# A change to a kernel

A Trainium2 kernel in raw Bass. Each change is traced through the code before it is run; then its result is given, and at the end why.

## The inputs

The reference program's inputs, by name, type and shape:

~~~text
L0_attn_x: float32 [8, 512, 256]
L0_attn_w_qkv: float32 [256, 768]
L0_attn_w_out: float32 [256, 256]
L0_attn_decay_param: float32 [16]
L0_ffn_router_w: float32 [32, 256]
L0_ffn_router_b: float32 [32]
L0_ffn_gate_w: float32 [32, 192, 256]
L0_ffn_up_w: float32 [32, 192, 256]
L0_ffn_down_w: float32 [32, 256, 192]
L0_ffn_shared_gate_w: float32 [192, 256]
L0_ffn_shared_up_w: float32 [192, 256]
L0_ffn_shared_down_w: float32 [256, 192]
~~~

## The kernel

This version passes the check below. Parts that the changes do not touch are left out, as marked.

~~~python
import concourse.bass as bass
from concourse import mybir
from contextlib import ExitStack
def moe_block(nc, x, w_qkv, w_out, decay_param, router_w, router_b, w_early, w_late, out):
    f32, f16, i32, u32 = mybir.dt.float32, mybir.dt.float16, mybir.dt.int32, mybir.dt.uint32
    ALU = mybir.AluOpType
    ACT = mybir.ActivationFunctionType
    AX = mybir.AxisListType
    P = 128
    NB, S, H = x.shape
    T = NB * S
    NT = T // P
    TS = S // P
    HC = H // P
    HEADS = decay_param.shape[0]
    D = H // HEADS
    E = router_w.shape[0]
    I = (w_early.shape[2] - 3 * H + HC * P) // (2 * HC)
    K = 4
# ... lines 20 to 25 left out
    EW = GUW + DNW
    NE = E + 1
    PREP = 3
    EARLY = PREP * NB
# ... lines 30 to 41 left out
    xv = x.rearrange("b (j p) h -> b p j h", p=P)
    ctx = ExitStack()
    with ctx:
# ... lines 45 to 48 left out
        def sem(name):
            return ctx.enter_context(nc.semaphore(name))
# ... lines 51 to 62 left out
        W = sb("W", [P, NE * EW], f16)
# ... lines 64 to 78 left out
        wout_sb = carve(HC * H).rearrange("p (c n) -> p c n", c=HC)
        kv = [carve(S) for _ in range(HC)]
        kphi = [carve(S) for _ in range(HC)]
        qks = [carve(S) for _ in range(HC)]
        qphi = [carve(S) for _ in range(HC)]
        ksum = [carve(S) for _ in range(HC)]
        kvsum = [carve(S) for _ in range(HC)]
# ... lines 86 to 90 left out
        head_sums = carve(P // D)
        minus16 = carve(P // 2).bitcast(f16)
# ... lines 93 to 95 left out
        wqkv_in = W[:, (EARLY - PREP) * EW:(EARLY - PREP) * EW + 2 * HC * 3 * H].bitcast(f32).rearrange("p (c n) -> p c n", c=HC)
# ... lines 97 to 102 left out
        x_sb = [carve(TS * H).rearrange("p (j h) -> p j h", j=TS) for _ in range(2)]
        x1_sb = carve(TS * H).rearrange("p (j h) -> p j h", j=TS)
        xT2 = [carve(H).bitcast(f16).rearrange("p (s c t) -> p s c t", s=2, c=HC) for _ in range(2)]
# ... lines 106 to 109 left out
        stage = [[carve(PART_AT[p + 1] - PART_AT[p]) for p in range(PARTS)] for _ in range(STAGES)]
# ... lines 111 to 115 left out
        ended = [carve(E) for _ in range(2)]
# ... lines 117 to 120 left out
        y_sb = [carve(H) for _ in range(ROUND)]
        xg_words = [carve(ROW // 2) for _ in range(XG)]
        xg = [words.bitcast(f16) for words in xg_words]
        xT = [carve(H).bitcast(f16).rearrange("p (s c t) -> p s c t", s=2, c=HC) for _ in range(2)]
        gate = carve(I)
        act32 = [carve(I) for _ in range(2)]
        halves = [words.bitcast(f16) for words in (half_word, carve(I))]
        aT = [carve(3 * P // 2).bitcast(f16).rearrange("p (n t) -> p n t", n=3) for _ in range(2)]
        sums = [[W[:, 2 * H * TS * (ACCS * b + n):2 * H * TS * (ACCS * b + n + 1)].bitcast(f32).rearrange("p (j h) -> p j h", j=TS)
                 for n in range(ACCS)] for b in range(NB)]
        ident32 = sb("ident32", [P, P], f32)
        ident16 = sb("ident16", [P, P], f16)
        decay_in = sb("decay_in", [HEADS, 1], f32)
        decay = sb("decay", [P, HC], f32)
        rb = sb("rb", [P, E], f32)
        rwT = sb("rwT", [P, HC, 2, E], f16)
# ... lines 137 to 143 left out
        before = sb("before", [P, P], f16)
# ... lines 145 to 151 left out
        picks = sb("picks", [P, TS * K * E], f16)
# ... lines 153 to 168 left out
        stats = [sb(f"stats{n}", [P, TS, 6], f32) for n in range(2)]
        mv = [sb(f"mv{n}", [P, TS, 2], f32) for n in range(2)]
        vare = [sb(f"vare{n}", [P, TS], f32) for n in range(2)]
        rstd = [sb(f"rstd{n}", [P, TS], f32) for n in range(2)]
        headsel = x1_sb[0:HEADS, 1, :]
        ones_row = x1_sb[0:1, 2, 0:P]
        rw_nat = x1_sb[0:E, 0, :]
        rb_row = x1_sb[0:1, 3, 0:E]
        psT = [ps(f"psT{n}", [P, 512]) for n in range(3)]
        psK = ps("psK", [P, S])
        psQ = ps("psQ", [P, S])
        psV = ps("psV", [P, S])
        psD = ps("psD", [P, 2, S])
        psX = [psT[0][:, 0:H].bitcast(f16), psT[1][:, 0:H].bitcast(f16)]
        psG = [psK, psQ]
        psN = [psK, psQ]
        psO = psT[2][:, 3 * P // 2:]
        psA = [bank[:, 0:3 * P // 2].bitcast(f16) for bank in (psV, psT[2])]
        psY = [psD[:, 0, 0:H], psD[:, 1, 0:H]]
        consts_loaded = sem("consts_loaded")
# ... lines 189 to 194 stand in the diff
        x1_stored = sem("x1_stored")
        xrow_stored = sem("xrow_stored")
        setup_pool = sem("setup_pool")
        consts_made = sem("consts_made")
        setup_mm = sem("setup_mm")
        setup_act = sem("setup_act")
        setup_dve = sem("setup_dve")
        ln_stats = [sem(f"ln_stats{n}") for n in range(2)]
        ln_aggr = [sem(f"ln_aggr{n}") for n in range(2)]
        ln_vare = [sem(f"ln_vare{n}") for n in range(2)]
        ln_rstd = [sem(f"ln_rstd{n}") for n in range(2)]
        ln_less, ln_shift = sem("ln_less"), sem("ln_shift")
        ln_words_made = sem("ln_words_made")
        xn_ready = sem("xn_ready")
        xn_transposed = sem("xn_transposed")
        xnT_hi, xn_less, xnT_ready = sem("xnT_hi"), sem("xn_less"), sem("xnT_ready")
        k_ready, q_ready, v_ready = sem("k_ready"), sem("q_ready"), sem("v_ready")
        k_acted, q_acted = sem("k_acted"), sem("q_acted")
        kphi_done, kv_done, ksum_done = sem("kphi_done"), sem("kv_done"), sem("ksum_done")
        qphi_done, kvsum_done = sem("qphi_done"), sem("kvsum_done")
# ... lines 215 to 234 left out
        ids_made, route_made = sem("ids_made"), sem("route_made")
# ... lines 236 to 245 left out
        late_loaded = [[sem(f"late_loaded{n}_{p}") for p in range(PARTS)] for n in range(STAGES)]
# ... lines 247 to 273 left out
        class Step:
            def __init__(self, b):
                self.b = b
                self.past, self.before, self.now, self.after = 2 <= b, 1 <= b <= NB, b < NB, b < NB - 1
# ... lines 278 to 287 left out
        def bank_of(kind, n):
            return psT[BANK[kind, n]]
        def rank_bank(b):
            return psV if b < NB - 2 else bank_of("rank", 0)
# ... lines 292 to 299 left out
        def wait_bank(eng, kind, n, b):
            at = [use[0:2] for use in BANK_ORDER].index((kind, n))
# ... lines 302 to 316 left out
        WS = 256.0
        QKV_ORDER = (1, 0, 2)
        @block.sync
        def _(sp):
            row_at = [[sp.alloc_register(f"row_at{half}_{n}") for n in range(BATCH)] for half in range(2)]
            row_of = [0] * TILES
            def rows_of(batch):
                sp.load(row_at[batch % 2], row_i[0:1, BATCH * batch:BATCH * (batch + 1)])
                for n, r in enumerate(row_at[batch % 2][0:ROUTED - BATCH * batch]):
                    row_of[NT + BATCH * batch + n] = sp.snap(r, min_val=0, max_val=E * CAP - P)
            def load_late(n, p):
                if n >= STAGES:
                    sp.wait_ge(late_lo, PARTS * (n - STAGES) + p + 1)
                sp.dma_start(stage[n % STAGES][p], w_late[n][:, PART_AT[p]:PART_AT[p + 1]]).then_inc(late_loaded[n % STAGES][p], 16)
            def load_tile(t):
                c = t % XG
                if t >= XG:
                    sp.wait_ge(x_turned, t - XG + 1)
                    if routed_tile(t - XG):
                        sp.wait_ge(share_picked, t - XG - NT + 1)
                if shared_tile(t):
                    sp.dma_start(xg_words[c][:, 0:H], xrow_tiles[t][:, 0:H]).then_inc(xg_loaded[c], 16)
                else:
                    if t == NT:
                        for j in range(NT - LISTS, NT):
                            sp.wait_ge(*listed(j))
                        sp.wait_ge(pads_listed, 16 * E)
# ... lines 344 to 351 stand in the diff
            sp.wait_ge(zeros_made, 1)
            for b in range(NB):
                sp.dma_start(acc_v[2][b], row_words).then_inc(zeros_stored, 16)
            sp.dma_start(acc[2][T:T + P], row_words[:, 0]).then_inc(zeros_stored, 16)
            def store_payload(b):
                sp.wait_ge(ids_made, b + 1)
                sp.wait_ge(share_done, b + 1)
                sp.dma_start(xrow_v[b][:, :, H:ROW // 2], payload).then_inc(pay_stored, 16)
            FIRST = XG
            def load_list(j):
                if j >= LISTS:
                    sp.wait_ge(*listed(j - LISTS))
                if j == 0:
                    sp.wait_ge(pad_stored, 16)
                sp.wait_ge(xrow_stored, 16 * (j // TS + 1))
                sp.wait_ge(pay_stored, 16 * (j // TS + 1))
                sp.dma_start(list_row[j % LISTS][:, :], xrow_tiles[j]).then_inc(list_loaded[j % LISTS], 16)
            def step(st):
                b = st.b
                if b >= 3:
                    for j in range(FETCHED[b], FETCHED[b] + 2):
# ... lines 373 to 376 left out
                if st.after:
# ... lines 378 to 390 left out
                if st.after:
# ... lines 392 to 396 left out
                if st.now:
                    if not st.before:
                        sp.wait_ge(setup_mm, 1)
                    else:
                        sp.wait_ge(x1_stored, 16 * b)
                    sp.dma_start(x1_sb, xv[b]).then_inc(residual_loaded, 16)
# ... lines 403 to 449 left out
        def _(pool):
            nc.gpsimd.memset(ident32[:, :], 0.0).then_inc(setup_pool, 1)
            nc.gpsimd.memset(row_words, 0.0).then_inc(zeros_made, 1)
            nc.gpsimd.memset(headsel, 0.0).then_inc(setup_pool, 1)
            nc.gpsimd.memset(ones_row, 1.0).then_inc(consts_made, 1)
            nc.gpsimd.memset(mhalf[:, :], -0.5).then_inc(consts_made, 1)
            pool.wait_ge(setup_pool, 2)
            nc.gpsimd.affine_select(out=ident32[:, :], in_=ident32[:, :], compare_op=ALU.not_equal, fill=1.0,
                                    base=0, pattern=[[-1, P]], channel_multiplier=1).then_inc(consts_made, 1)
            hv = headsel.rearrange("p (h d) -> p h d", d=D)
            nc.gpsimd.affine_select(out=hv, in_=hv, compare_op=ALU.not_equal, fill=1.0,
                                    base=0, pattern=[[-1, HEADS], [0, D]], channel_multiplier=1).then_inc(consts_made, 1)
            pool.wait_ge(consts_made, 4)
            nc.gpsimd.tensor_copy(ident16[:, :], ident32[:, :]).then_inc(consts_made, 1)
# ... lines 464 to 466 left out
            nc.gpsimd.memset(payload, 0.0).then_inc(route_made, 1)
            nc.gpsimd.memset(one16[:, :], 1.0).then_inc(route_made, 1)
            nc.gpsimd.memset(one[:, :], 1.0).then_inc(route_made, 1)
            nc.gpsimd.memset(seen[0][:, :, :], 1 / TS).then_inc(route_made, 1)
            pool.wait_ge(setup_pool, 5)
            nc.gpsimd.tensor_copy(iota_e[:, :], iota_i).then_inc(route_made, 1)
            nc.gpsimd.tensor_copy(row[:, :], tiles_i[:, 0:2]).then_inc(route_made, 1)
            nc.gpsimd.affine_select(out=before[:, :], in_=before[:, :], compare_op=ALU.is_ge, fill=0.0,
                                    base=-1, pattern=[[1, P]], channel_multiplier=-1).then_inc(route_made, 1)
# ... lines 476 to 506 left out
            def step(st):
# ... lines 508 to 511 left out
                if st.after:
# ... lines 513 to 521 left out
                if b >= 3:
                    list_some(5, 12)
                if st.now:
                    kv_sum_product(b, 0)
                    kv_sum_product(b, 1)
                list_some(12 if b >= 3 else 0, 20)
            root(0, 0)
            steps(step)
            number_rows(NB - 1)
            list_rows(LIST_FROM[NB + 1], K * NT, paced=True)
            pool.wait_ge(x1_stored, 16 * NB)
            pool.wait_ge(dump_stored, 16 * 2)
            pool.wait_ge(zeros_stored, 16 * (NB + 1))
            for t in range(NT - ROUND, NT):
                pool.wait_ge(*y_sent(t))
            for t in range(NT, TILES):
                pool.wait_ge(token_copied, t - NT + 1)
                pool.wait_ge(y_done, t + 1)
                if t - ACCS >= NT:
                    pool.wait_ge(*y_sent(t - ACCS))
                nc.gpsimd.indirect_dma_start(acc[t % ACCS][:, :], bass.IndirectOffsetOnAxis(ap=token[:, (t - NT) % DEEP:(t - NT) % DEEP + 1], axis=0),
# ... lines 543 to 548 stand in the diff
            act.dma_start(wout_sb, w_out.rearrange("(c p) n -> p c n", p=P)).then_inc(wout_loaded, 16)
            def norm_in(b):
                act.wait_ge(ln_shift, b + 1)
                if b >= 1:
# ... lines 553 to 571 stand in the diff
                if a_tile(t):
                    act.wait_ge(gu_ready, t + 1)
                    if t >= 1:
                        act.wait_ge(a_done, t)
                    nc.scalar.activation(gate, psG[t % 2][:, 0:I], ACT.Silu, scale=1 / WS).then_inc(silu_done, 1)
                if a_tile(t - 1):
                    u = (t - 1) % 2
                    act.wait_ge(a_turned, t)
                    nc.scalar.activation(aT[u].rearrange("p n t -> p (n t)"), psA[u], ACT.Copy).then_inc(aT_done, 1)
                if a_tile(t):
                    act.wait_ge(a_done, t + 1)
                    nc.scalar.activation(halves[t % 2][:, 0:I], act32[t % 2], ACT.Copy).then_inc(a_hi_done, 1)
                if a_tile(t - 2):
                    if t == 2:
                        act.wait_ge(xrow_stored, 16 * NB)
                    act.wait_ge(y_ready, t - 1)
                    if t - 2 >= ROUND:
                        act.wait_ge(*y_sent(t - 2 - ROUND))
                    if routed_tile(t - 2):
                        act.wait_ge(share_picked, t - 2 - NT + 1)
                        nc.scalar.activation(y_sb[(t - 2) % ROUND], psY[t % 2], ACT.Copy, scale=share[:, (t - 2 - NT) % DEEP:(t - 2 - NT) % DEEP + 1]).then_inc(y_done, 1)
                    else:
                        nc.scalar.activation(y_sb[(t - 2) % ROUND], psY[t % 2], ACT.Copy, scale=1 / WS).then_inc(y_done, 1)
                if late_part(t):
                    if t == 2:
                        act.wait_ge(proj_ready, 2 * NB)
                        act.wait_ge(attn_done, HC * NB)
                        act.wait_ge(split_done, 2 * NB)
                    late_high(*late_part(t))
            def late_high(n, p):
                act.wait_ge(late_loaded[n % STAGES][p], 16 * (n // STAGES + 1))
                hi, _, _ = w_halves(EARLY + n, p)
                nc.scalar.activation(hi, stage[n % STAGES][p], ACT.Copy, scale=WS).then_inc(late_hi, 1)
# ... lines 605 to 614 stand in the diff
                act.wait_ge(xn_less, HC * b + c + 1)
                nc.scalar.activation(xnT[:, 1, c, :], psN[c][:, :], ACT.Copy, scale=WS).then_inc(xnT_ready, 1)
            def rows_hi(b, h):
                act.wait_ge(xn2_ready, TS * b + 2 * h + 2)
                nc.scalar.activation(rows[:, 2 * h:2 * h + 2, 0:H], xn2[:, 2 * h:2 * h + 2], ACT.Copy).then_inc(hi_done, 1)
            def prep_high(b, n):
                act.wait_ge(prep_transposed, 9 * b + n + 1)
                dst, _, width = w_halves(PREP * b + n // 3, n % 3)
                nc.scalar.activation(dst, bank_of("prep", n)[:, 0:width], ACT.Copy, scale=WS).then_inc(prep_hi, 1)
            def prep_low(b, n):
                act.wait_ge(prep_less, 9 * b + n + 1)
                _, dst, width = w_halves(PREP * b + n // 3, n % 3)
                nc.scalar.activation(dst, bank_of("prep", n)[:, 0:width], ACT.Copy, scale=WS).then_inc(prep_lo, 1)
            def k_parts(b, c):
                act.wait_ge(k_ready, HC * b + c + 1)
                if b >= 1:
                    act.wait_ge(kvsum_done, HC * (b - 1) + c + 1)
                nc.scalar.activation(kv[c], psK[:, :], ACT.Exp, scale=1 / (WS * WS))
                nc.scalar.activation(kphi[c], psK[:, :], ACT.Relu, scale=1 / (WS * WS)).then_inc(k_acted, 1)
            def q_parts(b, c):
                act.wait_ge(q_ready, HC * b + c + 1)
                if b >= 1:
                    act.wait_ge(qkv_done, HC * (b - 1) + c + 1)
                nc.scalar.activation(qks[c], psQ[:, :], ACT.Exp, scale=1 / (WS * WS))
                nc.scalar.activation(qphi[c], psQ[:, :], ACT.Relu, scale=1 / (WS * WS)).then_inc(q_acted, 1)
            def spread_reciprocals(b):
                act.wait_ge(den_inverted, b + 1)
                if b >= 1:
                    act.wait_ge(split_done, 2 * b)
                nc.scalar.activation(attn_words.rearrange("p (n d) -> p n d", d=D), rden[:, :].unsqueeze(2).to_broadcast([P, TS * HEADS, D]), ACT.Copy).then_inc(rden_spread, 1)
            def xT2_out(b, j):
                act.wait_ge(xn2_transposed, TS * b + j + 1)
                if TS * b + j >= 2:
                    act.wait_ge(logits_ready, TS * b + j - 1)
                nc.scalar.activation(xT2[j % 2].rearrange("p s c t -> p (s c t)"),
                                     bank_of("xn2", j)[:, 0:H].bitcast(f16), ACT.Copy).then_inc(xT2_ready, 1)
            def step(st):
# ... lines 652 to 657 stand in the diff
                    spread_reciprocals(b - 1)
                    prep_high(b - 1, 8)
                if st.now:
                    prep_high(b, 0)
                if st.before:
                    prep_low(b - 1, 7)
                    prep_low(b - 1, 8)
                if st.now:
                    prep_low(b, 0)
                    prep_high(b, 1)
                    prep_high(b, 2)
                if st.after:
                    norm_in(b + 1)
                if b + 2 < NB:
                    act.wait_ge(xn_ready, TS * (b + 1))
                    act.dma_start(x_sb[b % 2], xv[b + 2]).then_inc(x_loaded[b % 2], 16)
                if st.now:
                    prep_low(b, 1)
                    q_parts(b, 0)
                    prep_low(b, 2)
                    prep_high(b, 3)
# ... lines 679 to 687 left out
                        for p in range(PARTS):
                            late_high(n, p)
                if st.before:
                    if b == 1:
                        act.wait_ge(zeros_stored, 16 * (NB + 1))
                    else:
                        act.wait_ge(xrow_stored, 16 * (b - 1))
                    rows_hi(b - 1, 0)
                    rows_hi(b - 1, 1)
                if st.after:
                    xn_out_high(b + 1)
                if st.now:
                    prep_low(b, 4)
                    prep_low(b, 5)
                if st.after:
                    xn_out_low(b + 1, 0)
                if st.now:
                    prep_high(b, 6)
                if st.after:
                    xn_out_low(b + 1, 1)
# ... lines 708 to 716 stand in the diff
        @block.vector
# ... lines 718 to 723 stand in the diff
                    nc.vector.bn_aggr(mv[n][:, j], stats[n][:, j]).then_inc(ln_aggr[n], 1)
            def norm_vare(n, b):
                if n == 0 and b >= 1:
                    dve.wait_ge(ln_shift, b)
                wait_apart(dve, ln_aggr[n], TS * b + TS, 2 + n)
                nc.vector.tensor_tensor(vare[n][:, :], mv[n][:, :, 1], eps_words[:, :], ALU.add).then_inc(ln_vare[n], 1)
            def norm_less(b):
                if b >= 1:
# ... lines 732 to 747 stand in the diff
            nc.vector.tensor_tensor(rwT[:, :, 1, :], psD[:, 0, 0:HC * E].rearrange("p (c e) -> p c e", c=HC),
                                    rwT[:, :, 0, :], ALU.subtract).then_inc(setup_dve, 1)
            dve.wait_ge(setup_dve, 2)
            nc.vector.memset(logits[:, :, :], 0.0).then_inc(logits_done, 1)
            nc.vector.reciprocal(decay[:, :], decay[:, :]).then_inc(setup_dve, 1)
            dve.wait_ge(setup_dve, 3)
            def norm(n, dst, src, b, done):
                dve.wait_ge(ln_rstd[n], b + 1)
                for j in range(TS):
                    nc.vector.tensor_scalar(dst[:, j], src[:, j], mv[n][:, j, 0:1], rstd[n][:, j:j + 1],
                                            ALU.subtract, ALU.mult).then_inc(done, 1)
            def add_logits(b):
                dve.wait_ge(logits_ready, TS * (b + 1))
                nc.vector.tensor_tensor(logits[:, :, :], psD[:, 1, 0:TS * E].rearrange("p (j e) -> p j e", e=E),
                                        rb[:, :].unsqueeze(1).to_broadcast([P, TS, E]), ALU.add).then_inc(logits_done, 1)
            def clip(b):
                dve.wait_ge(den_ready, b + 1)
                nc.vector.tensor_scalar(rden[:, :], psD[:, 0, 0:TS * HEADS], DEN_EPS, None, ALU.max).then_inc(den_clipped, 1)
            def invert(b):
                dve.wait_ge(den_clipped, b + 1)
# ... lines 768 to 776 left out
            def split_rows(b):
                for h in range(2):
                    part = slice(2 * h, 2 * h + 2)
# ... lines 780 to 788 left out
            def k_sum(b, c):
                n = HC * b + c
                dve.wait_ge(kphi_done, n + 1)
                nc.vector.tensor_tensor_scan(ksum[c], decay[:, c:c + 1].to_broadcast([P, S]), kphi[c], 0.0, ALU.mult, ALU.add).then_inc(ksum_done, 1)
            def k_times_v(b, c):
                dve.wait_ge(v_ready, HC * b + c + 1)
                dve.wait_ge(kphi_done, HC * b + c + 1)
                if not (isinstance(b, int) and b == 0):
                    dve.wait_ge(attn_done, HC * b)
                nc.vector.tensor_tensor(kv[c], psV[:, :], kphi[c], ALU.mult).then_inc(kv_done, 1)
            def kv_sum(b, c):
                dve.wait_ge(kv_done, HC * b + c + 1)
                nc.vector.tensor_tensor_scan(kvsum[c], decay[:, c:c + 1].to_broadcast([P, S]), kv[c], 0.0, ALU.mult, ALU.add).then_inc(kvsum_done, 1)
            def attend(b, c):
                if c == 0:
                    dve.wait_ge(rden_turned, b + 1)
                    dve.wait_ge(qkv_done, HC * (b + 1))
                nc.vector.tensor_tensor(attnT[:, c, :], kvsum[c], psD[:, c, :], ALU.mult).then_inc(attn_done, 1)
            def add_residual(b, h):
                if h == 0:
                    dve.wait_ge(residual_loaded, 16 * (b + 1))
                dve.wait_ge(proj_ready, 2 * b + h + 1)
                nc.vector.tensor_tensor(x1_sb[:, 2 * h:2 * h + 2], psD[:, h, :].rearrange("p (j h) -> p j h", h=H),
# ... lines 812 to 823 stand in the diff
                if st.before and st.now:
                    attend(b - 1, 0)
                    attend(b - 1, 1)
                if st.past:
                    largest_at(b - 2)
                if st.now:
# ... lines 830 to 836 stand in the diff
                if b == NB:
                    attend(b - 1, 0)
                    attend(b - 1, 1)
                if st.past:
                    count_rows(b - 2)
                if st.before:
                    add_residual(b - 1, 0)
                    add_residual(b - 1, 1)
                    dve.wait_ge(x1_done, 2 * b)
                    norm_stats(1, x1_sb, b - 1)
                if st.now:
                    phi_q(b, 0)
                    dve.wait_ge(ksum_done, HC * b + 1)
                    dve.wait_ge(qphi_done, HC * b + 1)
                    nc.vector.tensor_tensor(qks[0], qphi[0], ksum[0], ALU.mult).then_inc(qks_done, 1)
                if st.before:
                    norm_vare(1, b - 1)
                if st.past:
                    rank_picks(b - 2)
                if b == NB:
                    place(b - 2)
# ... lines 858 to 910 left out
            picks_v = picks[:, :].rearrange("p (j k e) -> p j k e", j=TS, k=K)
            ranked = picks[:, :].bitcast(mybir.dt.int16)
# ... lines 913 to 920 left out
            def place(b):
# ... lines 922 to 928 left out
                v.scalar_tensor_tensor(shares, shares, SCALE / WS, share_sum[:, :].unsqueeze(2).to_broadcast([P, TS, K]),
                                       ALU.mult, ALU.mult).then_inc(share_done, 1)
            def count_tiles():
                v = nc.vector
                dve.wait_ge(counts_ready, 1)
                v.tensor_copy(counts[:, :], psD[:, 0, 0:E]).then_inc(counts_kept, 1)
# ... lines 935 to 976 left out
            def dve_tile(t):
# ... lines 978 to 983 left out
                if a_tile(t):
                    dve.wait_ge(silu_done, t + 1)
                    nc.vector.scalar_tensor_tensor(act32[t % 2], psG[t % 2][:, I:GU], 1 / WS, gate, ALU.mult, ALU.mult).then_inc(a_done, 1)
# ... lines 987 to 1000 left out
                    late_low(*late_part(t - 1))
                if a_tile(t):
                    dve.wait_ge(a_hi_done, t + 1)
                    both = halves[t % 2]
                    nc.vector.tensor_tensor(both[:, I:2 * P], act32[t % 2][:, P:I], both[:, P:I], ALU.subtract).then_inc(a_split, 1)
                    nc.vector.tensor_tensor(both[:, 2 * P:3 * P], act32[t % 2][:, 0:P], both[:, 0:P], ALU.subtract).then_inc(a_split, 1)
                if t == 7:
                    tables_out()
            def late_low(n, p):
                dve.wait_ge(late_hi, PARTS * n + p + 1)
                hi, lo, _ = w_halves(EARLY + n, p)
                nc.vector.scalar_tensor_tensor(lo, stage[n % STAGES][p], WS, hi, ALU.mult, ALU.subtract).then_inc(late_lo, 1)
            dve.wait_ge(route_made, 7)
            steps(step)
            for t in range(TILES + 1):
                dve_tile(t)
            for b in range(NB):
                dve.wait_ge(sums_loaded[b], 16 * ACCS)
                nc.vector.tensor_tensor(sums[b][0], sums[b][0], sums[b][1], ALU.add).then_inc(pairs_added, 1)
                dve.wait_ge(pairs_added, b + 1)
# ... lines 1021 to 1026 stand in the diff
                nc.tensor.matmul(psT[0][:, c:c + 1], headsel[:, c * P:(c + 1) * P], decay_in[:, :], start=True, stop=True)
            nc.tensor.matmul(psT[1][:, 0:P], headsel[:, 0:P], headsel[:, 0:P], start=True, stop=True)
            nc.tensor.matmul(psV[:, 0:E], ones_row, rb_row, start=True, stop=True)
            for c in range(HC):
                last = nc.tensor.transpose(psD[:, 0, c * E:(c + 1) * E], rw_nat[:, c * P:(c + 1) * P], ident32[0:E, 0:E])
            last.then_inc(setup_mm, 1)
            def xn_in(b, c):
                pe.wait_ge(xn_ready, TS * b + TS)
                if b >= 1:
                    pe.wait_ge((k_acted, q_acted)[c], HC * b)
                for j in range(TS):
                    last = nc.tensor.matmul(psN[c][:, j * P:(j + 1) * P], xn[:, j, c * P:(c + 1) * P], ident32[:, :],
                                            start=(j == 0), stop=(j == TS - 1), is_transpose=True)
                last.then_inc(xn_transposed, 1)
            def xn_minus_high(b):
                if b == 0:
                    pe.wait_ge(minus_made, 1)
                for c in range(HC):
                    pe.wait_ge(xnT_hi, HC * b + c + 1)
                    nc.tensor.matmul(psN[c][:, :], minus16, xnT[:, 0, c, :], start=False, stop=True, skip_group_check=True).then_inc(xn_less, 1)
            def prep_in(b, n):
                bank, q, part = bank_of("prep", n), n // 3, n % 3
# ... lines 1049 to 1051 left out
                if part < HC:
                    for m in range(3):
                        last = nc.tensor.matmul(bank[:, m * P:(m + 1) * P], gu_nat[:, q, m, part * P:(part + 1) * P], ident32[:, :],
                                                start=(m == 0), stop=(m == 2), is_transpose=True)
                else:
                    for c in range(HC):
                        nc.tensor.matmul(bank[:, c * P:(c + 1) * P], dn_nat[:, q, c, 0:P], ident32[:, :],
                                         start=(c == 0), stop=False, is_transpose=True)
                        last = nc.tensor.matmul(bank[:, H + c * P:H + (c + 1) * P],
                                                dn_nat[:, q, c, P:I + IC], ident32[:, :],
                                                start=False, stop=(c == HC - 1), is_transpose=True)
                last.then_inc(prep_transposed, 1)
            def prep_minus_high(b, n):
                pe.wait_ge(prep_hi, 9 * b + n + 1)
                hi, _, width = w_halves(PREP * b + n // 3, n % 3)
                nc.tensor.matmul(bank_of("prep", n)[:, 0:width], minus16, hi, start=False, stop=True, skip_group_check=True).then_inc(prep_less, 1)
            def rank_rows(b):
# ... lines 1069 to 1077 left out
                if b == 0:
                    pe.wait_ge(route_made, 7)
# ... lines 1080 to 1084 left out
            def count():
                pe.wait_ge(seen_done, NB)
                pe.wait_ge(logits_done, NB + 1)
                for j in range(TS):
                    last = nc.tensor.matmul(psD[:, 0, 0:E], ones16, seen[NB % 2][:, j, :], start=(j == 0), stop=(j == TS - 1))
                last.then_inc(counts_ready, 1)
            def turn_owners():
                pe.wait_ge(owner_done, 1)
                for n in range(2):
                    width = min(P, LISTED - n * P)
                    nc.tensor.matmul(psO[:, n * P:n * P + width], owner[:, n:n + 1].to_broadcast([P, P]), ident32[:, 0:width], start=True, stop=True)
                    last = nc.tensor.transpose(psO[0:1, LISTED + n * P:LISTED + n * P + width], first_row[0:width, n:n + 1] if width < P else first_row[:, n:n + 1], ident32[0:width, 0:width])
# ... lines 1097 to 1102 left out
            expert_at = [[pe.alloc_register(f"expert_at{half}_{n}") for n in range(FEW)] for half in range(2)]
# ... lines 1104 to 1144 left out
                    for n in range(3):
                        last = nc.tensor.transpose(psA[u][:, n * P:(n + 1) * P], halves[u][:, n * P:(n + 1) * P], ident16[:, :])
                    last.then_inc(a_turned, 1)
                if t == 2:
                    pe.wait_ge(counts_kept, 1)
                if a_tile(t - 2):
                    u = t % 2
                    pe.wait_ge(aT_done, t - 1)
                    parts = ((0, 0, P), (1, 1, P), (2, 0, P), (0, 2, P), (1, 3, P))
                    for n, (part, q, height) in enumerate(parts):
                        last = nc.tensor.matmul(psY[u], aT[u][0:height, part], weights(t - 2, GUW + q * H, H, height), start=(n == 0), stop=(n == len(parts) - 1))
                    last.then_inc(y_ready, 1)
                if t == 7:
                    turn_owners()
                if routed_tile(t + 1):
                    for part in range(2 * HC):
                        pe.lower_ap(weights(t + 1, part * GU, GU))
            def hold_clock(n, bank=psV[:, :]):
                for _ in range(n):
                    nc.tensor.matmul(bank, ident16[:, :], W[:, 0:S], start=True, stop=True)
# ... lines 1165 to 1170 stand in the diff
                        pe.wait_ge(xnT_ready, HC * b + HC)
                    for h in range(HC):
                        last = nc.tensor.matmul(dst[:, :], wqkv[:, sw, h, which * H + c * P:which * H + (c + 1) * P], xnT[:, sx, h, :],
                                                start=(n == 0), stop=(n == 3 * HC - 1))
                        n += 1
                last.then_inc(ready, 1)
            def keys(b, c):
                if c == 0:
                    pe.wait_ge(xnT_ready, HC * b + 1)
                project(psK, b, c, 1, k_acted, k_ready)
            def queries(b, c):
                project(psQ, b, c, 0, q_acted, q_ready)
            def values(b, c):
                if c == 1 and b >= 2:
                    pe.wait_ge(picks_ranked, b - 1)
                project(psV, b, c, 2, kv_done, v_ready)
            def turn_reciprocals(b):
                pe.wait_ge(rden_spread, b + 1)
                pe.wait_ge(logits_done, b + 1)
                for c in range(HC):
                    for j in range(TS):
                        last = nc.tensor.transpose(psD[:, c, j * P:(j + 1) * P], rden_rows[:, j, c * P:(c + 1) * P], ident32[:, :])
                last.then_inc(rden_turned, 1)
            def attention_out(b, h):
                if b == 0:
                    pe.wait_ge(wout_scaled, 1)
                pe.wait_ge(attn_done, HC * (b + 1))
                for j in range(2 * h, 2 * h + 2):
                    for c in range(HC):
                        last = nc.tensor.matmul(psD[:, h, (j % 2) * H:(j % 2 + 1) * H], attnT[:, c, j * P:(j + 1) * P],
                                                wout_sb[:, c, :], start=(c == 0), stop=(c == HC - 1))
                last.then_inc(proj_ready, 1)
            def turn_rows(b, j):
                pe.wait_ge(split_done, 2 * b + j // 2 + 1)
                wait_bank(pe, "xn2", j, b)
                bank = bank_of("xn2", j)[:, 0:H].bitcast(f16)
                for s in range(2):
                    for c in range(HC):
                        last = nc.tensor.transpose(bank[:, (s * HC + c) * P:(s * HC + c + 1) * P],
                                                   rows[:, j, s * H + c * P:s * H + (c + 1) * P], ident16[:, :])
                last.then_inc(xn2_transposed, 1)
            def step(st):
# ... lines 1213 to 1261 left out
                if st.after:
# ... lines 1263 to 1266 left out
                if st.after:
# ... lines 1268 to 1270 left out
                if st.after:
                    xn_minus_high(b + 1)
                if b == NB - 1:
                    pe.wait_ge(k_acted, HC * NB)
                    hold_clock(8, psK[:, :])
# ... lines 1276 to 1280 left out
                if st.after:
                    keys(b + 1, 0)
                if st.now:
                    prep_minus_high(b, 6)
                if st.before:
                    turn_rows(b - 1, 2)
                    route(b - 1, 0)
                    route(b - 1, 1)
                if b == NB:
                    turn_rows(b - 1, 3)
                    route(b - 1, 2)
                    route(b - 1, 3)
            def route(b, j):
                pe.wait_ge(xT2_ready, TS * b + j + 1)
                if j == 0:
                    pe.wait_ge(x1_done, 2 * (b + 1))
                n = 0
                for sx, sw in ((0, 0), (0, 1), (1, 0)):
                    for c in range(HC):
                        last = nc.tensor.matmul(psD[:, 1, j * E:(j + 1) * E], xT2[j % 2][:, sx, c, :], rwT[:, c, sw, :],
                                                start=(n == 0), stop=(n == 3 * HC - 1))
                        n += 1
                last.then_inc(logits_ready, 1)
# ... lines 1304 to 1322 stand in the diff
                pe_tile(t)
_INS = ['L0_attn_x', 'L0_attn_w_qkv', 'L0_attn_w_out', 'L0_attn_decay_param', 'L0_ffn_router_w', 'L0_ffn_router_b',
        'L0_ffn_gate_w', 'L0_ffn_up_w', 'L0_ffn_down_w', 'L0_ffn_shared_gate_w', 'L0_ffn_shared_up_w', 'L0_ffn_shared_down_w']
_OUTS = [((8, 512, 256), 'float32')]
def turned_blocks(gate, up, down):
    import numpy as _np
    n, i, h = gate.shape
    gu = _np.concatenate([gate, up], axis=1).reshape(n, 2 * i, h // 128, 128).transpose(0, 3, 2, 1).reshape(n, 128, -1)
    turned = down.transpose(0, 2, 1)
    return _np.concatenate([gu, turned[:, :128], _np.concatenate([turned[:, 128:], turned[:, 128:]], axis=1)], axis=2)
def row_blocks(gate, up, down):
    import numpy as _np
    n, i, h = gate.shape
    gu = _np.concatenate([gate, up], axis=1).reshape(n, 2 * i // 128, 128, h).transpose(0, 2, 1, 3).reshape(n, 128, -1)
    dn = _np.concatenate([down, down[:, :, 128:]], axis=2).reshape(n, h // 128, 128, -1).transpose(0, 2, 1, 3).reshape(n, 128, -1)
    return _np.concatenate([gu, dn], axis=2)
def kernel(**inputs):
    import numpy as _np
    import concourse.bacc as _bacc
    from concourse import mybir as _mybir
# ... lines 1343 to 1359 left out
~~~

## The check

Each version is built for the chip and then run in the instruction-level simulator with its race detector on. The run must end, and the outputs must be finite and agree with the reference within bounds. A version can fail by a data race, a semaphore race, a deadlock, NaN or inf, wrong values, a read of memory that it has not written, or a refusal by the build. The simulator fills memory that was never written with NaN and refuses most reads of bytes that still belong to an earlier tile.

## Change 1, to the kernel above

~~~diff
--- before.py
+++ after.py
@@ -189,6 +189,8 @@
         wqkv_loaded, wqkv_hi, wqkv_lo = sem("wqkv_loaded"), sem("wqkv_hi"), sem("wqkv_lo")
         wout_loaded, wout_scaled = sem("wout_loaded"), sem("wout_scaled")
         x_loaded = [sem(f"x_loaded{n}") for n in range(2)]
+        first_x_loaded = [sem(f"first_x_loaded{h}") for h in range(2)]
+        warm_made = sem("warm_made")
         residual_loaded = sem("residual_loaded")
         wstage_loaded = [sem(f"wstage_loaded{q}") for q in range(PREP)]
         minus_made = sem("minus_made")
@@ -344,8 +346,8 @@
                     if (t - NT) % BATCH == 0:
                         rows_of((t - NT) // BATCH)
                     sp.dma_start(xg_words[c], xlist[bass.ds(row_of[t], P)]).then_inc(xg_loaded[c], 16)
-            sp.dma_start(x_sb[0], xv[0]).then_inc(x_loaded[0], 16)
-            sp.dma_start(wqkv_in, w_qkv.rearrange("(c p) n -> p c n", p=P)).then_inc(wqkv_loaded, 16)
+            for h in range(2):
+                sp.dma_start(x_sb[0][:, 2 * h:2 * h + 2], xv[0][:, 2 * h:2 * h + 2]).then_inc(first_x_loaded[h], 16)
             sp.dma_start(x_sb[1], xv[1]).then_inc(x_loaded[1], 16)
             for q in range(PREP):
                 load_expert(sp, 0, q)
@@ -543,6 +545,7 @@
                                              y_sb[t % ROUND], None, compute_op=ALU.add).then_inc(y_stored[t % ROUND], 16)
         @block.scalar
         def _(act):
+            act.dma_start(wqkv_in, w_qkv.rearrange("(c p) n -> p c n", p=P)).then_inc(wqkv_loaded, 16)
             act.dma_start(decay_in[:, :], decay_param.rearrange("(h o) -> h o", o=1)).then_inc(consts_loaded, 16)
             act.dma_start(rb_row, router_b.rearrange("(o e) -> o e", o=1)).then_inc(consts_loaded, 16)
             act.dma_start(rw_nat, router_w).then_inc(consts_loaded, 16)
@@ -553,19 +556,18 @@
                     act.wait_ge(xn_transposed, HC * b)
                 for j in range(TS):
                     nc.scalar.activation(xn[:, j], x_sb[b % 2][:, j], ACT.Identity, bias=shift[:, j:j + 1], scale=rstd[0][:, j:j + 1]).then_inc(xn_ready, 1)
-            act.wait_ge(wqkv_loaded, 16)
-            for which in QKV_ORDER:
-                cols = slice(which * H, (which + 1) * H)
+            def wqkv_high(n):
+                cols = slice(QKV_ORDER[n] * H, (QKV_ORDER[n] + 1) * H)
                 nc.scalar.activation(wqkv[:, 0, :, cols], wqkv_in[:, :, cols], ACT.Copy, scale=WS).then_inc(wqkv_hi, 1)
-            norm_in(0)
-            act.wait_ge(setup_mm, 1)
-            nc.scalar.activation(decay[:, :], psT[0][:, 0:HC], ACT.Exp, scale=-1.0).then_inc(setup_act, 1)
-            nc.scalar.activation(head_sums, psT[1][:, 0:P].rearrange("p (h d) -> p h d", d=D)[:, :, 0], ACT.Copy).then_inc(setup_act, 1)
-            nc.scalar.activation(rb[:, :], psV[:, 0:E], ACT.Copy).then_inc(setup_act, 1)
-            nc.scalar.activation(rwT[:, :, 0, :], psD[:, 0, 0:HC * E].rearrange("p (c e) -> p c e", c=HC), ACT.Copy).then_inc(setup_act, 1)
-            nc.scalar.activation(minus16, ident32[:, :], ACT.Copy, scale=-1 / WS).then_inc(minus_made, 1)
-            act.wait_ge(wout_loaded, 16)
-            nc.scalar.activation(wout_sb, wout_sb, ACT.Copy, scale=1 / (WS * WS)).then_inc(wout_scaled, 1)
+            def copies():
+                act.wait_ge(setup_mm, 1)
+                nc.scalar.activation(decay[:, :], psT[0][:, 0:HC], ACT.Exp, scale=-1.0).then_inc(setup_act, 1)
+                nc.scalar.activation(head_sums, psT[1][:, 0:P].rearrange("p (h d) -> p h d", d=D)[:, :, 0], ACT.Copy).then_inc(setup_act, 1)
+                nc.scalar.activation(rb[:, :], psV[:, 0:E], ACT.Copy).then_inc(setup_act, 1)
+                nc.scalar.activation(rwT[:, :, 0, :], psD[:, 0, 0:HC * E].rearrange("p (c e) -> p c e", c=HC), ACT.Copy).then_inc(setup_act, 1)
+            def scale_out():
+                act.wait_ge(wout_loaded, 16)
+                nc.scalar.activation(wout_sb, wout_sb, ACT.Copy, scale=1 / (WS * WS)).then_inc(wout_scaled, 1)
             def act_tile(t):
                 if t == 0:
                     share_out(NB - 1)
@@ -605,10 +607,10 @@
             def share_out(b):
                 act.wait_ge(share_shifted, b + 1)
                 nc.scalar.activation(shares, shares, ACT.Exp).then_inc(share_exp, 1)
-            def xn_out_high(b):
+            def xn_out_high(b, chunks=range(HC)):
                 if b >= 1:
                     act.wait_ge(v_ready, HC * b)
-                for c in range(HC):
+                for c in chunks:
                     act.wait_ge(xn_transposed, HC * b + c + 1)
                     nc.scalar.activation(xnT[:, 0, c, :], psN[c][:, :], ACT.Copy, scale=WS).then_inc(xnT_hi, 1)
             def xn_out_low(b, c):
@@ -652,6 +654,8 @@
                 b = st.b
                 if st.now:
                     k_parts(b, 0)
+                if b == 0:
+                    scale_out()
                 if st.before:
                     prep_low(b - 1, 6)
                     prep_high(b - 1, 7)
@@ -708,9 +712,17 @@
                 if st.before:
                     for j in range(TS):
                         xT2_out(b - 1, j)
+            act.wait_ge(wqkv_loaded, 16)
+            wqkv_high(0)
+            norm_in(0)
+            act.wait_ge(consts_made, 4)
+            nc.scalar.activation(minus16, ident32[:, :], ACT.Copy, scale=-1 / WS).then_inc(minus_made, 1)
+            wqkv_high(1)
             xn_out_high(0)
+            wqkv_high(2)
             for c in range(HC):
                 xn_out_low(0, c)
+            copies()
             steps(step)
             for t in range(TILES + 2):
                 act_tile(t)
@@ -718,6 +730,8 @@
         def _(dve):
             def norm_stats(n, src, b):
                 for j in range(TS):
+                    if n == 0 and b == 0 and j % 2 == 0:
+                        dve.wait_ge(first_x_loaded[j // 2], 16)
                     nc.vector.bn_stats(stats[n][:, j], src[:, j]).then_inc(ln_stats[n], 1)
                 wait_apart(dve, ln_stats[n], TS * b + TS, n)
                 for j in range(TS):
@@ -732,16 +746,23 @@
                     dve.wait_ge(ln_shift, b)
                 dve.wait_ge(ln_aggr[0], TS * b + TS)
                 nc.vector.tensor_tensor(less, mv[0][:, :, 0], minus_words[:, :], ALU.mult).then_inc(ln_less, 1)
+            def norm_stats_in(b):
+                dve.wait_ge(x_loaded[b % 2], 16 * ((b + 1) // 2))
+                norm_stats(0, x_sb[b % 2], b)
+            nc.vector.memset(picks[:, :], 1.0).then_inc(warm_made, 1)
             nc.vector.memset(eps_words[:, :], LN_EPS).then_inc(ln_words_made, 1)
             nc.vector.memset(minus_words[:, :], -1.0).then_inc(ln_words_made, 1)
             dve.wait_ge(ln_words_made, 2)
-            dve.wait_ge(x_loaded[0], 16)
             norm_stats(0, x_sb[0], 0)
             norm_vare(0, 0)
             norm_less(0)
             for n, which in enumerate(QKV_ORDER):
                 cols = slice(which * H, (which + 1) * H)
                 dve.wait_ge(wqkv_hi, n + 1)
+                if n == 1:
+                    norm_stats_in(1)
+                    norm_vare(0, 1)
+                    norm_less(1)
                 nc.vector.scalar_tensor_tensor(wqkv[:, 1, :, cols], wqkv_in[:, :, cols], WS, wqkv[:, 0, :, cols], ALU.mult, ALU.subtract).then_inc(wqkv_lo, 1)
             dve.wait_ge(setup_act, 4)
             nc.vector.tensor_scalar(decay[:, :], decay[:, :], 1.0, None, ALU.add).then_inc(setup_dve, 1)
@@ -812,12 +833,11 @@
                                         x1_sb[:, 2 * h:2 * h + 2], ALU.add).then_inc(x1_done, 1)
             def step(st):
                 b = st.b
-                if st.after:
-                    dve.wait_ge(x_loaded[(b + 1) % 2], 16 * ((b + 1) // 2 + 1))
-                    norm_stats(0, x_sb[(b + 1) % 2], b + 1)
+                if st.after and b >= 1:
+                    norm_stats_in(b + 1)
                 if st.past:
                     largest(b - 2)
-                if st.after:
+                if st.after and b >= 1:
                     norm_vare(0, b + 1)
                 if st.now:
                     phi_k(b, 0)
@@ -830,7 +850,7 @@
                     k_times_v(b, 0)
                 if st.past:
                     choose(b - 2)
-                if st.after:
+                if st.after and b >= 1:
                     norm_less(b + 1)
                 if st.now:
                     k_sum(b, 0)
@@ -1021,6 +1041,11 @@
                 nc.vector.tensor_tensor(sums[b][0], sums[b][0], sums[b][2], ALU.add).then_inc(sums_added, 1)
         @block.tensor
         def _(pe):
+            def warm_up(n, bank):
+                for _ in range(n):
+                    nc.tensor.matmul(bank, picks[:, 0:P], picks[:, :], start=True, stop=True)
+            pe.wait_ge(warm_made, 1)
+            warm_up(13, psK[:, :])
             pe.wait_ge(consts_made, 5)
             pe.wait_ge(consts_loaded, 48)
             for c in range(HC):
@@ -1165,6 +1190,10 @@
             def project(dst, b, c, which, acted, ready):
                 if HC * b + c >= 1:
                     pe.wait_ge(acted, HC * b + c)
+                if HC * b + c == 0 and which != 1:
+                    pe.wait_ge(wqkv_lo, QKV_ORDER.index(which) + 1)
+                if HC * b + c == 0 and which == 2:
+                    pe.wait_ge(setup_act, 4)
                 n = 0
                 for sx, sw in ((0, 0), (0, 1), (1, 0)):
                     if sx == 1 and c == 0 and which == 1:
@@ -1304,19 +1333,20 @@
             def den(b):
                 pe.wait_ge(qks_done, b + 1)
                 pe.wait_ge(qks_made, b + 1)
-                if b >= 1:
+                if b == 0:
+                    pe.wait_ge(setup_dve, 3)
+                else:
                     pe.wait_ge(x1_done, 2 * b)
                 for c in range(HC):
                     for j in range(TS):
                         n = j * HEADS + c * P // D
                         last = nc.tensor.matmul(psD[:, 0, n:n + P // D], qks[c][:, j * P:(j + 1) * P], head_sums, start=True, stop=True)
                 last.then_inc(den_ready, 1)
+            warm_up(4, psQ[:, :])
             for c in range(HC):
                 xn_in(0, c)
-            pe.wait_ge(setup_dve, 3)
-            pe.wait_ge(wqkv_lo, len(QKV_ORDER))
-            pe.wait_ge(route_made, 7)
             xn_minus_high(0)
+            pe.wait_ge(wqkv_lo, 1)
             keys(0, 0)
             steps(step)
             for t in range(TILES + 2):
~~~

### Trace

1. The hunks, in order.
- Names: adds semaphores `first_x_loaded[0..1]` and `warm_made`.
- SP: x tile 0 goes in two halves onto `first_x_loaded`. The `wqkv_in` load leaves SP.
- ACT start: the `wqkv_in` load is now its first DMA.
- ACT setup: becomes `wqkv_high(n)`, `copies()` and `scale_out()`. `minus16` moves out.
- `xn_out_high`: gains a `chunks` argument.
- ACT step 0: `scale_out()` follows `k_parts(0, 0)`.
- ACT prologue: wqkv 0, norm_in(0), minus16, wqkv 1, high, wqkv 2, low, copies.
- DVE `norm_stats`: two half waits for tile 0.
- DVE prologue: `norm_stats_in`, a memset of `picks`, and the statistics of tile 1 inside the wqkv loop.
- DVE step: the statistics blocks run only for b >= 1.
- PE start: 13 warm-up matmuls into psK.
- `project`: new waits on `wqkv_lo` and `setup_act`.
- `den` and PE prologue: `setup_dve` wait moved into `den(0)`, 4 warm-ups into psQ, and the `setup_dve`, `wqkv_lo` 3 and `route_made` waits dropped.

2. `x_loaded` counts. `x_loaded[0]` no longer counts tile 0. The wait is now `16 * ((b + 1) // 2)`. Tile 1: bank 1, 16, from SP. Tile 2: bank 0, 16, from the ACT DMA of step 0. Tile 3: bank 1, 32 (SP, then step 1). Tile 4: bank 0, 32 (steps 0 and 2). Tile 7: bank 1, 64 (SP, steps 1, 3, 5). Each wait equals all increments issued up to that load, and the next load of the slot waits for `xn_ready`. The Trainium skill's page "DMA: Bandwidth & Descriptors" warns about two DMAs in flight on one semaphore; each slot has at most one, and the two halves of tile 0 have separate semaphores. Closed.

3. Tile 0 halves. `norm_stats(0, x_sb[0], 0)` waits `first_x_loaded[0]` at j=0 and `[1]` at j=2, matching columns 0:2 and 2:4. ACT reads `x_sb[0]` in `norm_in(0)` after `ln_shift` 1, which follows DVE's aggregates. Ordered.

4. Does the earlier tile 1 work let Pool overwrite `rstd[0]` or `shift` while `norm_in(0)` still reads them? DVE reaches `norm_vare(0, 1)` after `dve.wait_ge(wqkv_hi, 2)`. ACT issues `wqkv_high(1)` after `norm_in(0)`, and ScalarE's queue is strict FIFO, so that increment follows those reads. `vare[0]` and `less` are guarded by `ln_shift` >= 1 in `norm_vare` and `norm_less`. Closed by the n == 1 placement.

5. Does that work deadlock? `ln_shift` 1 needs only the tile 0 statistics and Pool's `root(0, 0)` side; before the change `norm_in(0)` also needed it before any step on ACT. `wqkv_hi` 2 on ACT needs `consts_made` 4, which Pool raises without DVE. `xn_out_high(0)` needs PE's `xn_in(0, c)`, which needs `consts_made` 5, `consts_loaded` 48, `xn_ready` 4 and `warm_made` 1; the memset for the last is first on DVE. `xn_out_low` needs `xn_less`, fed by `minus_made` and `xnT_hi`. `copies()` needs `setup_mm`, issued by PE before `xn_in`. Then `k_parts(0, 0)` needs `keys(0, 0)`, which needs `wqkv_lo` 1 and `xnT_ready` 2. Nothing turns back.

6. `minus16` early. It reads ident32. `consts_made` reaches 4 by two memsets and both affine_selects; the fifth increment waits for 4 first. So value 4 covers the ident32 select. No other increment can stand in.

7. Warm-up operands. `picks` is f16 `[P, TS*K*E]`, stationary `[P, 128]`, moving 16E columns into a 512-wide bank. Is 16E = 512? S = 512 gives TS = 4, K = 4, and 4096 tokens times 4 picks make 128 tiles' worth. `turn_owners` needs two blocks, and 2*LISTED must fit psO's 512 - 192 = 320 columns, so LISTED <= 160. That is consistent with 128 + 32 and E = 32, although the line that defines LISTED is left out. With E = 32 the shapes agree. DVE writes all of `picks` before `warm_made`. Later DVE writes of `picks` come after many waits on PE.

8. Warm-up banks. psK and psQ are written by PE and then by PE's `xn_in`, with `start=(j == 0)` clearing the bits again. Nothing else reads them earlier. TensorE matmuls complete in program order. Closed.

9. Removed PE waits, bank by bank. `keys(0, 0)` writes psK: `xnT_ready` 1 says `xn_out_low(0, 0)` has read it. It reads hi and lo of K: `wqkv_lo` 1 follows `wqkv_hi` 1. `queries(0, 0)` waits `wqkv_lo` 2 and writes psQ after `xnT_ready` 2, taken inside `keys(0, 0)`. `values(0, 0)` waits `wqkv_lo` 3 and `setup_act` 4, so the ACT read of `psV[:, 0:E]` is over.

10. psD. ACT reads `psD[:, 0]` in `copies()` and DVE reads it for `rwT[:, :, 1]`, then `setup_dve` reaches 3. The first step write is `den(0)`, which now waits `setup_dve` 3. That also covers `head_sums`, because DVE waited `setup_act` 4. `route` reads `rwT` later. Closed.

11. psT[0] and psT[1]. `copies()` reads `psT[0][:, 0:HC]` and `psT[1][:, 0:P]` after `xn_out_low(0, 1)`, and PE is no longer held by `setup_dve` 3 before `steps`. Can `prep_in(0, 0)` or `prep_in(0, 1)` write those banks first? ACT runs `copies()` before `prep_high(0, 0)`, which orders the consumer, and PE only once it has waited for that `prep_hi`. `prep_in` is safe if it follows `values(0, 0)` on PE (`setup_act` 4 there). The PE step's first lines and `wait_bank`'s body are left out, so this stays open. The explicit `setup_act` wait in `values` suggests that it is the first consumer among the reused banks, but the printed lines do not prove it.

12. `route_made` 7. `rank_rows` has its own `if b == 0: pe.wait_ge(route_made, 7)`, and DVE waits 7 before its steps. Closed.

13. `scale_out` in step 0. `attention_out(0)` waits `wout_scaled` 1, raised on ACT in step 0 well before; `wout_loaded` is issued at ACT's start. `wqkv_in` on ACT's queue still has `wqkv_loaded` 16 before its first read on ACT, and DVE reads after `wqkv_hi`. Closed.

14. Weighing. No printed line yields a fault. The riskiest access is PE's first write of psT[0] or psT[1] against the reads in `copies()`; the line that would close it is `pe.wait_ge(setup_act, 4)` in `project`, given `values(0, 0)` ahead of `prep_in`. Should that order be otherwise, the failure would be a data race on PSUM. A pass is the more likely forecast.

Verdict before the run: it passes the check (chance of passing: 70 in 100).

### Result

The version passed the check. It also gave the right result on a Trainium2 chip.

## Why change 1 passed

A near version failed with a data race:

~~~text
PsumBankConflict: PSUM bank conflict (core 0): PE WRITE(psV) and the earlier Activation READ(psV) both use PSUM bank 5, partitions 0-31, and nothing orders them: the earlier instruction is Activation instruction #20 and engine PE is only synchronized with Activation instructions through #17.
Prior Instruction I-3631 : ACT Activation out=[dt.float32@rb_set:[[32, 128], [1, 32]]] in=[dt.float32@psV_set:[[512, 128], [1, 32]], 0, 1, 0] func=ActivationFunctionType.Copy  update:S[setup_act]++1
[cut]
~~~

From that version to this one:

~~~diff
--- before.py
+++ after.py
@@ -1193,4 +1193,6 @@
                 if HC * b + c == 0 and which != 1:
                     pe.wait_ge(wqkv_lo, QKV_ORDER.index(which) + 1)
+                if HC * b + c == 0 and which == 2:
+                    pe.wait_ge(setup_act, 4)
                 n = 0
                 for sx, sw in ((0, 0), (0, 1), (1, 0)):
@@ -1332,5 +1334,7 @@
                 pe.wait_ge(qks_done, b + 1)
                 pe.wait_ge(qks_made, b + 1)
-                if b >= 1:
+                if b == 0:
+                    pe.wait_ge(setup_dve, 3)
+                else:
                     pe.wait_ge(x1_done, 2 * b)
                 for c in range(HC):
~~~

The easiest place to break is the setup data parked in PSUM. The change moves the four reads in `copies()` behind `xn_out_low(0, c)` and removes PE's `pe.wait_ge(setup_dve, 3)` ahead of `steps(step)`. That wait used to protect psV and psD, because DVE reaches it only after `dve.wait_ge(setup_act, 4)`.

`keys(0, 0)` gives PE only `xnT_ready` 2. Counting ACT's five DMAs and then its activations, the second `xn_out_low` is #17 and `rb[:, :]` from `psV[:, 0:E]` is #20. These are the two numbers in the message: the read is #20, and PE is synchronized through #17. The PE write of psV is likely the first projection in `values(0, 0)`.

`pe.wait_ge(setup_act, 4)` for `which == 2` closes it, since the fourth increment follows the rb copy on ScalarE's strict FIFO queue. The near version lacked that line and `pe.wait_ge(setup_dve, 3)` in `den(0)`. The second line covers psD, which both ACT and DVE read for `rwT`.

The rule comes from the message, and the Trainium skill's PSUM page agrees: accesses by two engines to one bank and quadrant must be ordered, whatever the columns.

The trace in hindsight. The forecast was right. Step 9 decided it: it pairs the psV read in `copies()` with `setup_act` 4 ahead of `values(0, 0)`, the pair in the near version's message. Step 10 does the same for psD. 

Step 7 inferred E = 32 by way of LISTED; the message prints 32 columns for the rb copy, which confirms it. Step 12 placed the `route_made` wait in `rank_rows` across left-out lines, and step 10's "first step write is `den(0)`" also rests on left-out lines. Step 11 left psT[0] and psT[1] open; the simulator's pass shows those reads ordered there, but the ordering line stays unprinted. Step 14 ranked that pair as riskiest, while the near run broke on psV.

To carry over. When a setup-wide wait is removed from PE and the setup copies move later on ACT, list every PSUM bank those copies read. For each, find the wait before PE's first new write that counts past the last such read.
